# A change to a kernel

A Trainium2 kernel in raw Bass. Each change is traced through the code before it is run; then its result is given, and at the end why.

## The inputs

From the reference program:

~~~python
kernel_name = 'mk_lm_tower_d2_tok_ids512_r4_3ffe05'
~~~

The reference program's inputs, by name, type and shape:

~~~text
x: int32 [4, 1024]
itok_BS_2_50255: int32 [4, 1024]
L0_tok_weight: float32 [50257, 128]
L0_attn_A: float32 [64, 64]
L0_attn_Bm: float32 [64, 128]
L0_attn_C: float32 [128, 64]
L0_attn_gamma: float32 [128]
L0_attn_beta: float32 [128]
L0_ffn_gfc1_w: float32 [128, 128]
L0_ffn_gfc1_b: float32 [128]
L0_ffn_gfc2_w: float32 [8, 128]
L0_ffn_gfc2_b: float32 [8]
L0_ffn_W1: float32 [512, 128]
L0_ffn_b1: float32 [512]
L0_ffn_W2: float32 [128, 512]
L0_ffn_b2: float32 [128]
L0_ffn_ln_g: float32 [128]
L0_ffn_ln_b: float32 [128]
L0_ffn_tv_W1: float32 [8, 512, 128]
L0_ffn_tv_b1: float32 [8, 512]
L0_ffn_tv_W2: float32 [8, 128, 512]
L0_ffn_tv_b2: float32 [8, 128]
L0_ffn_tv_ln_g: float32 [8, 128]
L0_ffn_tv_ln_b: float32 [8, 128]
L1_attn_Wqk: float32 [128, 256]
L1_attn_bqk: float32 [256]
L1_attn_lepe_w: float32 [128, 1, 3]
L1_attn_lepe_b: float32 [128]
L1_ffn_ln1_g: float32 [128]
L1_ffn_ln1_b: float32 [128]
L1_ffn_wq: float32 [128, 128]
L1_ffn_wk: float32 [128, 128]
L1_ffn_wv: float32 [128, 128]
L1_ffn_wo: float32 [128, 128]
L1_ffn_ln2_g: float32 [128]
L1_ffn_ln2_b: float32 [128]
L1_ffn_wr: float32 [128, 64]
L1_ffn_w1: float32 [64, 128, 512]
L1_ffn_b1: float32 [64, 512]
L1_ffn_w2: float32 [64, 512, 128]
L1_ffn_b2: float32 [64, 128]
~~~

## The kernel

This version passes the check below. Parts that the changes do not touch are left out, as marked.

~~~python
from contextlib import ExitStack
import numpy as np
import concourse.bass as bass
from concourse import mybir
F32 = mybir.dt.float32
BF16 = mybir.dt.bfloat16
I32 = mybir.dt.int32
U32 = mybir.dt.uint32
ALU = mybir.AluOpType
ACT = mybir.ActivationFunctionType
AXX = mybir.AxisListType.X
P = 128
B, S, H = 4, 1024, 128
T = B * S
NT = T // P
TB = S // P
GT = 4
NG = NT // GT
GC = GT * P
EPS = 1e-5
RSQRT_MAGIC = 1597463007.0
D_STATE = 64
CHUNK = 16
NC = S // CHUNK
CLAMP = 1e6
FLT_MAX = 3.4028234e38
FFN = 512
NE0 = 8
NM = FFN // P
NH, DH = 8, 16
E1 = 64
CAP = 2 * (T * 2 // E1)
HALVES = CAP // P
ROW = H + 2
class Chain:
    def __init__(self, eng, sem):
        self.eng, self.sem, self.n = eng, sem, 0
    def step(self, ins):
        self.n += 1
        ins.then_inc(self.sem, 1)
        return ins
    def wait(self):
        self.eng.wait_ge(self.sem, self.n)
    def do(self, ins):
        self.step(ins)
        self.wait()
class Norm:
    def __init__(self, stage, tag, src, xn, banks, copy_out, ident, again=None):
# ... lines 49 to 58 left out
        self.stats_ready = stage.sem(f"{tag}_stats_ready")
        self.xn_ready = stage.sem(f"{tag}_xn_ready")
        self.turned = stage.sem(f"{tag}_turned")
        self.x_t_ready = stage.sem(f"{tag}_x_t_ready")
# ... lines 63 to 88 left out
    def rsqrt(self, dve, chain, r, var, sq):
        chain.do(dve.tensor_scalar(r.bitcast(I32), var.bitcast(I32), -0.5, RSQRT_MAGIC, ALU.mult, ALU.add))
        for _ in range(3):
            chain.do(dve.tensor_tensor(sq, r, r, ALU.mult))
            chain.do(dve.scalar_tensor_tensor(sq, sq, -0.5, var, ALU.mult, ALU.mult))
            chain.do(dve.scalar_tensor_tensor(r, sq, 1.5, r, ALU.add, ALU.mult))
    def act_apply(self, act, g):
        act.wait_ge(self.stats_ready, g + 1)
        for n in range(GT * g, GT * g + GT):
            last = act.activation(self.xn(n), self.src(n), ACT.Identity,
                                  bias=self.shift[:, n:n + 1], scale=self.rstd[:, n:n + 1])
        if self.again is not None:
            if g >= 2:
                act.wait_ge(self.turned, g - 1)
            for n in range(GT * g, GT * g + GT):
                last = act.activation(self.again(n), self.src(n), ACT.Identity,
                                      bias=self.shift2[:, n:n + 1], scale=self.rstd2[:, n:n + 1])
        last.then_inc(self.xn_ready, 1)
    def pe(self, pe, g):
        pe.wait_ge(self.xn_ready, g + 1)
        if g >= 2:
            pe.wait_ge(self.x_t_ready, g - 1)
        bank = self.banks[g % 2]
        for j in range(GT):
            last = pe.transpose(bank[:, j * P:(j + 1) * P], (self.again or self.xn)(GT * g + j), self.ident[:])
        last.then_inc(self.turned, 1)
    def act_copy(self, act, g):
        act.wait_ge(self.turned, g + 1)
        self.copy_out(act, g, self.banks[g % 2]).then_inc(self.x_t_ready, 1)
def tile_of(t):
    return lambda n: t[:, n, :]
class Stage:
    def __init__(self, nc, k, tag, recycle=False):
        self.nc, self.tag, self.ctx, self.recycle, self.sems = nc, tag, ExitStack(), recycle, []
    def __enter__(self):
        self.ctx.__enter__()
        return self
    def __exit__(self, *exc):
        if self.recycle and exc[0] is None:
            self.nc.clear_and_free_semaphores(self.sems)
            self.nc.all_engine_barrier()
        return self.ctx.__exit__(*exc)
    def sb(self, name, shape, dt):
        return self.ctx.enter_context(self.nc.sbuf_tensor(self.tag + name, shape, dt))
    def sem(self, name):
        self.sems.append(self.nc.alloc_semaphore(name=self.tag + name))
        return self.sems[-1]
def embed_and_scan(nc, d, k):
    hres = k.hres
    with Stage(nc, k, "scan_", recycle=True) as st:
        sb, sem = st.sb, st.sem
# ... lines 140 to 172 left out
        pool_chain, h1_ready = sem("pool_chain"), sem("h1_ready")
        norm = Norm(st, "n0", tile_of(hres), tile_of(e1), [k.ps[0], k.ps[1]],
                    lambda act, g, bank: act.activation(x_t[:, g * GC:(g + 1) * GC], bank[:], ACT.Copy), k.ident)
        norm2 = Norm(st, "n1", tile_of(gel), tile_of(yn), None, None, None)
        def at_pos(t, i, s):
            half = T // 2
            return t[:, s * half:(s + 1) * half].rearrange("c (m i) -> c i m", i=CHUNK)[:, i, :]
        with nc.Block() as block:
            @block.sync
            def _(sp):
                sp.dma_start(ids[:], d["ids"]).then_inc(ids_in, 16)
                for dst, src in ((k.ident[:], d["ident"]), (bm_t[:], d["bm_t"]), (c_t[:], d["c_t"]),
                                 (q_pow[:, 0, :], d["a_t"]), (p_pow[:, 0, :], d["a"]),
                                 (gamma[:], d["gamma_b"]), (beta[:], d["beta_b"])):
                    sp.dma_start(dst, src).then_inc(small_in, 16)
# ... lines 188 to 209 left out
            def _(dve):
# ... lines 211 to 226 left out
                for g in range(NG):
                    dve.wait_ge(gathered[g], 16 * 2 * GT)
                    for n in range(GT * g, GT * g + GT):
                        chain.step(dve.scalar_tensor_tensor(hres[:, n, :], e2[:, n, :], differ[:, n:n + 1],
                                                            e1[:, n, :], ALU.mult, ALU.add))
                    chain.wait()
# ... lines 233 to 256 left out
                def stats(g):
                    if g % 2 == 0:
                        dve.wait_ge(y_kept, g + 2)
                    norm2.dve(dve, chain, g)
                def scale(g):
                    dve.wait_ge(norm2.xn_ready, g + 1)
                    if g >= 2:
                        dve.wait_ge(guarded, 3 * (g - 1))
                    dve.tensor_tensor(ya[:, g % 2, :].rearrange("p (n c) -> p n c", c=H),
                                      yn[:, GT * g:GT * g + GT, :], gamma4, ALU.mult).then_inc(scaled, 1)
                def guard(g):
                    s = g % 2
                    dve.wait_ge(guarded, 3 * (g + 1))
                    chain.do(dve.tensor_tensor(known[:, s, :], yb[:, s, :], yb[:, s, :], ALU.is_equal))
                    chain.do(dve.copy_predicated(yd[:, s, :], known[:, s, :].bitcast(U32), yc[:, s, :]))
                    chain.do(dve.copy_predicated(yd[:, s, :], finite[:, s, :].bitcast(U32), yb[:, s, :]))
                    hv = hres[:, GT * g:GT * g + GT, :]
                    dve.tensor_tensor(hv, hv, yd[:, s, :].rearrange("p (n c) -> p n c", c=H), ALU.add).then_inc(h1_ready, 1)
                for g in range(NG + 2):
                    if g < NG:
# ... lines 277 to 293 left out
                def gelu(g):
                    act.wait_ge(y_done, g + 1)
                    act.activation(gel[:, GT * g:GT * g + GT, :].rearrange("p n c -> p (n c)"), k.ps[4 + g % 4][:],
                                   ACT.Gelu).then_inc(y_kept, 1)
# ... lines 298 to 353 left out
def task_ffn(nc, d, k):
    hres = k.hres
    R = P // NE0
    G1, G2 = FFN // R, H // R
    K9 = NE0 + 1
    with Stage(nc, k, "ffn_") as st:
# ... lines 360 to 399 left out
        lnb_added, h2_ready = sem("lnb_added"), sem("h2_ready")
        norm = Norm(st, "n0", tile_of(hres), tile_of(xn), [k.ps[0], k.ps[1]],
                    lambda act, g, bank: act.activation(x_t[:, g * GC:(g + 1) * GC], bank[:], ACT.Copy), k.ident)
        res = lambda n: k.ps[4 + n // GT % 4][:, n % GT * P:(n % GT + 1) * P]
# ... lines 404 to 408 left out
        with nc.Block() as block:
            @block.sync
            def _(sp):
                for dst, src in gate_loads:
                    sp.dma_start(dst, d[src]).then_inc(gate_in, 16)
                for dst, src in merge_loads:
                    sp.dma_start(dst, d[src]).then_inc(merge_in, 16)
            @block.gpsimd
            def _(pool):
                lnb4 = ln_gb[:, None, H:2 * H].to_broadcast([P, GT, H])
                pool.wait_ge(bias_kept, 2)
                for g in range(NG):
                    pool.wait_ge(norm.xn_ready, g + 1)
                    hv = hres[:, GT * g:GT * g + GT, :]
                    pool.tensor_tensor(hv, hv, lnb4, ALU.add).then_inc(lnb_added, 1)
            @block.vector
            def _(dve):
# ... lines 426 to 463 left out
                def hidden(u):
                    for m in (2, 3):
                        dve.wait_ge(hid_done, NM * u + m + 1)
                        if u >= 2:
                            dve.wait_ge(res_done, u - 1)
                        dve.tensor_scalar(hid[:, u % 2, m, :], k.ps[m][:], b1m[:, m, u // 2:u // 2 + 1], 0.0,
                                          ALU.add, ALU.max).then_inc(hid_dve, 1)
                def finish(g):
                    dve.wait_ge(norm2.xn_ready, g + 1)
                    rv = rn[:, GT * g:GT * g + GT, :]
                    hv = hres[:, GT * g:GT * g + GT, :]
                    chain.do(dve.tensor_tensor(rv, rv, lng4, ALU.mult))
                    dve.wait_ge(lnb_added, g + 1)
                    dve.tensor_tensor(hv, hv, rv, ALU.add).then_inc(h2_ready, 1)
                for u in range(NG):
                    hidden(u)
# ... lines 480 to 491 left out
                def gate(g):
                    act.wait_ge(gate_done, g + 1)
                    if g >= 2:
                        act.wait_ge(gate_summed, g - 1)
                    act.activation(gate_out[:, g % 2, :], k.ps[2 + g % 2][:], ACT.Relu, bias=gfc1_b[:, 0:1],
                                   accum_out=sums[:, g:g + 1]).then_inc(gate_summed, 1)
# ... lines 498 to 506 left out
                def hidden(u):
                    for m in (0, 1):
                        act.wait_ge(hid_done, NM * u + m + 1)
                        if u >= 2:
                            act.wait_ge(res_done, u - 1)
                        act.activation(hid[:, u % 2, m, :], k.ps[m][:], ACT.Relu,
                                       bias=b1m[:, m, u // 2:u // 2 + 1]).then_inc(hid_act, 1)
# ... lines 514 to 520 left out
            def _(pe):
                def gate(g):
                    pe.wait_ge(norm.x_t_ready, g + 1)
                    if g >= 2:
                        pe.wait_ge(gate_summed, g - 1)
                    pe.matmul(k.ps[2 + g % 2][:], gfc1_t[:], x_t[:, g * GC:(g + 1) * GC], start=True,
                              stop=True).then_inc(gate_done, 1)
# ... lines 528 to 550 left out
                pe.wait_ge(merge_kept, 2)
                for m in range(NM):
                    pe.matmul(k.ps[0][:, m * B:(m + 1) * B], tv_b1[:, m * P:(m + 1) * P], g9[:], start=True, stop=True)
                pe.matmul(k.ps[1][:, 0:2 * H], merge_w[:], tv_ln[:], start=True, stop=True).then_inc(bias_done, 1)
                pe.wait_ge(merge_kept, 8)
                pe.wait_ge(bias_kept, 2)
                def hidden(u):
                    for m in range(NM):
                        if u >= 1:
                            pe.wait_ge((hid_act, hid_dve)[m // 2], 2 * (u - 1) + m % 2 + 1)
                        pe.matmul(k.ps[m][:], w1m[:, u // 2, m * P:(m + 1) * P], x_t[:, u * GC:(u + 1) * GC],
                                  start=True, stop=True).then_inc(hid_done, 1)
                def product(u):
                    pe.wait_ge(hid_act, 2 * (u + 1))
                    pe.wait_ge(hid_dve, 2 * (u + 1))
                    if u >= 4:
                        pe.wait_ge(norm2.xn_ready, u - 3)
                    for j in range(GT):
                        n = GT * u + j
                        pe.matmul(res(n), x_t[:, n * P:(n + 1) * P], k.ident[:], start=True, stop=False)
                        pe.matmul(res(n), g9_wide[:, u // 2, :], tv_b2[:], start=False, stop=False)
                        for m in range(NM):
                            last = pe.matmul(res(n), hid[:, u % 2, m, j * P:(j + 1) * P], w2m[:, m, u // 2, :],
                                             start=False, stop=(m == NM - 1))
                    last.then_inc(res_done, 1)
                for u in range(NG + 1):
                    if u < NG:
                        hidden(u)
                    if u >= 1:
                        product(u - 1)
def linear_attention(nc, d, k):
    hres = k.hres
    BT = 2 * GC
    with Stage(nc, k, "lin_", recycle=True) as st:
        sb, sem = st.sb, st.sem
        xn = sb("xn", [P, NT, H], F32)
        x_t = sb("x_t", [P, B, S + 2], F32)
        w_qk = sb("w_qk", [P, 2 * H], F32)
        b_q = sb("b_q", [P, 1], F32)
        b_k = sb("b_k", [1, H], F32)
        ones = sb("ones", [P, P], F32)
        cos_tok, sin_tok = sb("cos_tok", [P, TB, H], F32), sb("sin_tok", [P, TB, H], F32)
        cos_feat, sin_feat = sb("cos_feat", [P, S], F32), sb("sin_feat", [P, S], F32)
        rot, rot_t = sb("rot", [P, P], F32), sb("rot_t", [P, P], F32)
        head_mask = sb("head_mask", [P, P], F32)
        head_cols = sb("head_cols", [P, NH], F32)
        lepe_w = sb("lepe_w", [P, 3], F32)
        lepe_diag = sb("lepe_diag", [P, 3, P], F32)
        lepe_b = sb("lepe_b", [P, H], F32)
        ex = sb("ex", [P, 4, GC], F32)
        rl = sb("rl", [P, 4, GC], F32)
        kk = sb("kk", [P, 2, TB, H], F32)
        k_cos, k_sin = sb("k_cos", [P, 2, TB, H], F32), sb("k_sin", [P, 2, TB, H], F32)
        qq = sb("qq", [P, 2, BT], F32)
        q_cos, q_sin = sb("q_cos", [P, 2, BT], F32), sb("q_sin", [P, 2, BT], F32)
        k_sum = sb("k_sum", [P, 2, H], F32)
        m2 = sb("m2", [P, H], F32)
        kv, kv_rot = sb("kv", [P, H], F32), sb("kv_rot", [P, H], F32)
        k_mean = sb("k_mean", [P, 1], F32)
        k_cols = sb("k_cols", [P, NH], F32)
        z = sb("z", [P, GT * NH], F32)
        mixed = sb("mixed", [P, GC], F32)
        loaded = sem("loaded")
        dve_chain, pool_chain = sem("dve_chain"), sem("pool_chain")
        pads_ready, lepe_ready, lepe_b_added = sem("pads_ready"), sem("lepe_ready"), sem("lepe_b_added")
        proj_done, elu_parts, elu_ready = sem("proj_done"), sem("elu_parts"), sem("elu_ready")
        cos_ready, sin_ready, ksum_ready = sem("cos_ready"), sem("sin_ready"), sem("ksum_ready")
        m_done, m2_kept, kv_done, kv_kept = sem("m_done"), sem("m2_kept"), sem("kv_done"), sem("kv_kept")
        kv_rot_done, kv_rot_kept = sem("kv_rot_done"), sem("kv_rot_kept")
        out_done, num_used, h3_ready = sem("out_done"), sem("num_used"), sem("h3_ready")
        def copy_out(act, g, bank):
            at = 1 + g % 2 * GC
            return act.activation(x_t[:, g // 2, at:at + GC], bank[:], ACT.Copy)
        norm = Norm(st, "n0", tile_of(hres), tile_of(xn), [k.ps[0], k.ps[1]], copy_out, k.ident)
        loads = ((w_qk[:], "w_qk"), (b_q[:], "b_q"), (b_k[:], "b_k"), (ones[:], "ones"), (cos_tok[:], "cos_tok"),
                 (sin_tok[:], "sin_tok"), (cos_feat[:], "cos_feat"), (sin_feat[:], "sin_feat"), (rot[:], "rot"),
                 (rot_t[:], "rot_t"), (head_mask[:], "head_mask"), (head_cols[:], "head_cols"),
                 (lepe_w[:], "lepe_w"), (lepe_b[:], "lepe_b"))
        UNITS = 4
        def tok(t, b, h):
            return t[:, b % 2, GT * h:GT * h + GT, :].rearrange("p n c -> p (n c)")
        with nc.Block() as block:
            @block.sync
            def _(sp):
                for dst, src in loads:
                    sp.dma_start(dst, d[src]).then_inc(loaded, 16)
                zeros_out(sp, k)
            @block.gpsimd
            def _(pool):
                pool.memset(k.xa[:], 0.0).then_inc(k.zeroed, 1)
                for b in range(B):
                    pool.memset(x_t[:, b, 0:1], 0.0).then_inc(pads_ready, 1)
                    pool.memset(x_t[:, b, S + 1:S + 2], 0.0).then_inc(pads_ready, 1)
                pool.wait_ge(loaded, 16 * len(loads))
                lepe_b4 = lepe_b[:, None, :].to_broadcast([P, GT, H])
                for g in range(NG):
                    pool.wait_ge(norm.xn_ready, g + 1)
                    hv = hres[:, GT * g:GT * g + GT, :]
                    pool.tensor_tensor(hv, hv, lepe_b4, ALU.add).then_inc(lepe_b_added, 1)
                for b in range(B):
                    for u in range(UNITS):
                        h = u % 2
                        pool.wait_ge(elu_ready, UNITS * b + u + 1)
                        if u < 2:
                            if b >= 2:
                                pool.wait_ge(m_done, b - 1)
                            pool.tensor_tensor(tok(k_sin, b, h), tok(kk, b, h),
                                               sin_tok[:, GT * h:GT * h + GT, :].rearrange("p n c -> p (n c)"),
                                               ALU.mult).then_inc(sin_ready, 1)
                        else:
                            if b >= 2:
                                pool.wait_ge(out_done, 2 * (b - 1))
                            cols = slice(h * GC, (h + 1) * GC)
                            pool.tensor_tensor(q_sin[:, b % 2, cols], qq[:, b % 2, cols], sin_feat[:, cols],
                                               ALU.mult).then_inc(sin_ready, 1)
            @block.vector
            def _(dve):
                chain = Chain(dve, dve_chain)
                norm.dve(dve, chain, 0)
                norm.dve(dve, chain, 2)
                dve.wait_ge(loaded, 16 * len(loads))
                for j in range(3):
                    dve.tensor_scalar(lepe_diag[:, j, :], k.ident[:], lepe_w[:, j:j + 1], None,
                                      ALU.mult).then_inc(lepe_ready, 1)
                def elus(b):
                    for u in range(UNITS):
                        h, n = u % 2, UNITS * b + u
                        dve.wait_ge(elu_parts, 2 * (n + 1))
                        if b >= 2:
                            dve.wait_ge(m_done if u < 2 else out_done, b - 1 if u < 2 else 2 * (b - 1))
                            dve.wait_ge(sin_ready, UNITS * (b - 2) + u + 1)
                        v = tok(kk, b, h) if u < 2 else qq[:, b % 2, h * GC:(h + 1) * GC]
                        dve.scalar_tensor_tensor(v, ex[:, n % 4, :], 1.0, rl[:, n % 4, :], ALU.min,
                                                 ALU.add).then_inc(elu_ready, 1)
                        dve.wait_ge(elu_ready, n + 1)
                        if u < 2:
                            dve.tensor_tensor(tok(k_cos, b, h), v,
                                              cos_tok[:, GT * h:GT * h + GT, :].rearrange("p n c -> p (n c)"),
                                              ALU.mult).then_inc(cos_ready, 1)
                        else:
                            cols = slice(h * GC, (h + 1) * GC)
                            dve.tensor_tensor(q_cos[:, b % 2, cols], v, cos_feat[:, cols],
                                              ALU.mult).then_inc(cos_ready, 1)
                    if b >= 2:
                        dve.wait_ge(kv_done, b - 1)
                    dve.tensor_reduce(k_sum[:, b % 2, :], kk[:, b % 2].rearrange("p n c -> p c n"), AXX,
                                      ALU.add).then_inc(ksum_ready, 1)
                def matrices(b):
                    dve.wait_ge(m_done, b + 1)
                    dve.tensor_copy(m2[:], k.ps[5][:, 0:H]).then_inc(m2_kept, 1)
                    chain.do(dve.tensor_copy(k_mean[:], k.ps[5][:, 2 * H:2 * H + 1]))
                    if b:
                        dve.wait_ge(out_done, 2 * b)
                    chain.step(dve.tensor_scalar(k_cols[:], head_cols[:], k_mean[:, 0:1], None, ALU.mult))
                    dve.wait_ge(kv_done, b + 1)
                    chain.do(dve.tensor_tensor(kv[:], k.ps[4][:, 0:H], head_mask[:], ALU.mult))
                    dve.sem_inc(kv_kept, 1)
                    dve.wait_ge(kv_rot_done, b + 1)
                    dve.tensor_copy(kv_rot[:], k.ps[5][:, H:2 * H]).then_inc(kv_rot_kept, 1)
                def outputs(g):
                    dve.wait_ge(out_done, g + 1)
                    chain.do(dve.tensor_scalar(z[:], k.ps[4][:, P:P + GT * NH], 1e-6, None, ALU.add))
                    chain.do(dve.reciprocal(z[:], z[:]))
                    chain.do(dve.tensor_tensor(mixed[:].rearrange("p (m e) -> p m e", e=DH),
                                               k.ps[6][:].rearrange("p (m e) -> p m e", e=DH),
                                               z[:, :, None].to_broadcast([P, GT * NH, DH]), ALU.mult))
                    dve.sem_inc(num_used, 1)
                    dve.wait_ge(lepe_b_added, g + 1)
                    hv = hres[:, GT * g:GT * g + GT, :].rearrange("p n c -> p (n c)")
                    chain.do(dve.tensor_tensor(hv, hv, mixed[:], ALU.add))
                    dve.tensor_tensor(hv, hv, k.ps[7][:], ALU.add).then_inc(h3_ready, 1)
                for b in range(B + 1):
                    if b + 2 < B:
                        norm.dve(dve, chain, 2 * (b + 2))
                    if b < B:
                        elus(b)
                    if b >= 1:
                        matrices(b - 1)
                        outputs(2 * b - 2)
                        outputs(2 * b - 1)
                dve.wait_ge(h3_ready, NG)
            @block.scalar
            def _(act):
                for g in (0, 1):
                    norm.act_apply(act, g)
                for g in (0, 1):
                    norm.act_copy(act, g)
                act.wait_ge(loaded, 16 * len(loads))
                for n in range(UNITS * B):
                    u = n % UNITS
                    if u == 0:
                        for g in range(n // 2 + 2, min(n // 2 + 4, NG)):
                            norm.act_apply(act, g)
                    act.wait_ge(proj_done, n + 1)
                    if n >= 4:
                        act.wait_ge(elu_ready, n - 3)
                    bias = 0.0 if u < 2 else b_q[:, 0:1]
                    act.activation(ex[:, n % 4, :], k.ps[2 + u % 2][:], ACT.Exp, bias=bias).then_inc(elu_parts, 1)
                    act.activation(rl[:, n % 4, :], k.ps[2 + u % 2][:], ACT.Relu, bias=bias).then_inc(elu_parts, 1)
                    if u == UNITS - 1:
                        for g in range(n // UNITS * 2 + 2, min(n // UNITS * 2 + 4, NG)):
                            norm.act_copy(act, g)
            @block.tensor
            def _(pe):
                for g in (0, 1):
                    norm.pe(pe, g)
                pe.wait_ge(loaded, 16 * len(loads))
                pe.wait_ge(pads_ready, 2 * B)
                pe.wait_ge(lepe_ready, 3)
                def project(b):
                    pe.wait_ge(norm.x_t_ready, 2 * b + 2)
                    for u in range(UNITS):
                        h = u % 2
                        if UNITS * b + u >= 2:
                            pe.wait_ge(elu_parts, 2 * (UNITS * b + u - 1))
                        bank = k.ps[2 + u % 2]
                        if u < 2:
                            for j in range(GT):
                                at = 1 + (GT * h + j) * P
                                out = bank[:, j * P:(j + 1) * P]
                                pe.matmul(out, ones[0:1, :], b_k[:], start=True, stop=False)
                                last = pe.matmul(out, x_t[:, b, at:at + P], w_qk[:, H:2 * H], start=False, stop=True)
                        else:
                            last = pe.matmul(bank[:], w_qk[:, 0:H], x_t[:, b, 1 + h * GC:1 + (h + 1) * GC],
                                             start=True, stop=True)
                        last.then_inc(proj_done, 1)
                def matrices(b):
                    pe.wait_ge(cos_ready, UNITS * b + 2)
                    pe.wait_ge(sin_ready, UNITS * b + 2)
                    pe.wait_ge(ksum_ready, b + 1)
                    if b:
                        pe.wait_ge(num_used, 2 * b)
                    for part, bank in ((k_cos, k.ps[4]), (k_sin, k.ps[5])):
                        for n in range(TB):
                            pe.matmul(bank[:, 0:H], part[:, b % 2, n, :], xn[:, TB * b + n, :], start=(n == 0),
                                      stop=(n == TB - 1 and part is k_sin))
                    pe.matmul(k.ps[5][:, 2 * H:2 * H + 1], k_sum[:, b % 2, :], ones[:, 0:1], start=True,
                              stop=True).then_inc(m_done, 1)
                    pe.wait_ge(m2_kept, b + 1)
                    pe.matmul(k.ps[4][:, 0:H], rot_t[:], m2[:], start=False, stop=True).then_inc(kv_done, 1)
                    pe.wait_ge(kv_kept, b + 1)
                    pe.matmul(k.ps[5][:, H:2 * H], rot[:], kv[:], start=True, stop=True).then_inc(kv_rot_done, 1)
                    pe.wait_ge(kv_rot_kept, b + 1)
                def outputs(g):
                    b, h = g // 2, g % 2
                    pe.wait_ge(cos_ready, UNITS * b + 4)
                    pe.wait_ge(sin_ready, UNITS * b + 4)
                    if g:
                        pe.wait_ge(num_used, g)
                    for j in range(GT):
                        cols = slice(h * GC + j * P, h * GC + (j + 1) * P)
                        pe.matmul(k.ps[4][:, P + j * NH:P + (j + 1) * NH], qq[:, b % 2, cols], k_cols[:], start=True, stop=True)
                        num = k.ps[6][:, j * P:(j + 1) * P]
                        pe.matmul(num, q_cos[:, b % 2, cols], kv[:], start=True, stop=False)
                        pe.matmul(num, q_sin[:, b % 2, cols], kv_rot[:], start=False, stop=True)
                    if g:
                        pe.wait_ge(h3_ready, g)
                    for j in range(GT):
                        cols = slice(h * GC + j * P, h * GC + (j + 1) * P)
                        for t in range(3):
                            last = pe.matmul(k.ps[7][:, j * P:(j + 1) * P], x_t[:, b, cols.start + t:cols.stop + t],
                                             lepe_diag[:, t, :], start=(t == 0), stop=(t == 2))
                    last.then_inc(out_done, 1)
                for b in range(B + 1):
                    if b < B:
                        project(b)
                    for g in range(2 * b + 2, min(2 * b + 4, NG)):
                        norm.pe(pe, g)
                    if b >= 1:
                        matrices(b - 1)
                        outputs(2 * b - 2)
                        outputs(2 * b - 1)
def softmax_attention(nc, d, k):
    hres = k.hres
    HG = 4
    UNITS = B * NH // HG
    STEPS = 2 * (TB // 2) * HG
    MAXES = HG * TB * 2
    AHEAD = MAXES + 12
    Q_TERMS, K_TERMS = (0, 0, 0, 1, 1, 2), (0, 1, 2, 0, 1, 0)
    ROWS = len(Q_TERMS) * DH
    SLOTS, P_SLOTS = 3, 8
    LAST = UNITS * STEPS
    GROUPS = LAST // HG
    terms_dram = nc.dram_tensor("terms_dram", (2, B, 3, H, S), BF16).ap()
    max_dram = nc.dram_tensor("max_dram", (UNITS, 3, HG, S), BF16).ap()
    with Stage(nc, k, "att_") as st:
        sb, sem = st.sb, st.sem
        xa = k.xa
        x1 = sb("x1", [P, 2, GT, H], F32)
        x_t = sb("x_t", [P, T], F32)
        att = x_t[:].rearrange("p (n c) -> p n c", c=H)
        w_q, w_k, w_v, w_o = (sb(n, [P, H], F32) for n in ("w_q", "w_k", "w_v", "w_o"))
        ln_g, ln_b = sb("ln_g", [P, 1], F32), sb("ln_b", [P, 1], F32)
        ident16 = sb("ident16", [P, P], BF16)
        vv = sb("vv", [P, NT, NH, 2 * DH], F32)
        terms = sb("terms", [P, 4, 3, GC], BF16)
        rest = sb("rest", [P, 4, GC], F32)
        q6 = sb("q6", [P, SLOTS, HG, S], BF16)
        k6 = sb("k6", [P, SLOTS, HG, S], BF16)
        probs = sb("probs", [P, P_SLOTS, 2 * GC], F32)
        maxes = sb("maxes", [P, 2, MAXES], F32)
        row_max = sb("row_max", [P, 2, MAXES // 2], F32)
        max_terms = sb("max_terms", [P, 3, MAXES // 2], BF16)
        max_rows = sb("max_rows", [3 * MAXES // 2, P], BF16)
        mixed = sb("mixed", [P, GC], F32)
        r_sum = sb("r_sum", [P, GT, HG], F32)
        att_t = sb("att_t", [P, 2, GC], F32)
        loaded, v_set, ones_set = sem("loaded"), sem("v_set"), sem("ones_set")
        dve_chain = sem("dve_chain")
        qk_done, v_done, v_kept = sem("qk_done"), sem("v_done"), sem("v_kept")
        term1, rest1, term2, term3 = sem("term1"), sem("rest1"), sem("term2"), sem("term3")
        terms_out = [sem(f"terms_out{i}") for i in range(4)]
        qk_in = [sem(f"qk_in{i}") for i in range(SLOTS)]
        max_in = [sem(f"max_in{i}") for i in range(SLOTS)]
        tile_scored, bank_freed = sem("tile_scored"), sem("bank_freed")
        max_split, max_turned, max_out = sem("max_split"), sem("max_turned"), sem("max_out")
        scored, exp_done, pv_done = sem("scored"), sem("exp_done"), sem("pv_done")
        mixed_kept, mixed_turned = sem("mixed_kept"), sem("mixed_turned")
        att_turned, att_t_ready, wo_done, h4_ready = sem("att_turned"), sem("att_t_ready"), sem("wo_done"), sem("h4_ready")
        norm = Norm(st, "n0", tile_of(hres), tile_of(xa), [k.ps[0], k.ps[1]],
                    lambda act, g, bank: act.activation(x_t[:, g * GC:(g + 1) * GC], bank[:], ACT.Identity,
                                                        bias=ln_b[:, 0:1], scale=ln_g[:, 0:1]), k.ident,
                    again=lambda n: x1[:, n // GT % 2, n % GT, :])
        loads = ((w_q[:], "w_q"), (w_k[:], "w_k"), (w_v[:], "w_v"), (w_o[:], "w_o"), (ln_g[:], "ln1_g"),
                 (ln_b[:], "ln1_b"))
        def step_of(t):
            u, s = divmod(t, STEPS)
            return u, s // (STEPS // 2), s // HG % (TB // 2), s % HG
        def max_of(i):
            u, r = divmod(i, MAXES)
            return u, r // (2 * TB), r // 2 % TB, r % 2
        def maxes_at(t):
            if t < 0:
                return range(AHEAD)
            return range(min(AHEAD + 2 * t, UNITS * MAXES), min(AHEAD + 2 * t + 2, UNITS * MAXES))
        PV_LAG, KEEP_LAG, TURN_LAG = 5, 8, 9
        def group_at(t, lag):
            n = t - lag
            return n // HG if n >= 0 and n % HG == 0 and n // HG < GROUPS else None
        def output_at(t, lag):
            g = group_at(t, lag)
            return None if g is None or g % (TB // 2) != TB // 2 - 1 else g // (TB // 2)
        SPARE = (4, 5, 7)
        stream, use_of = {}, {}
        def use(t, kind, x):
            stream[t].append((len(use_of), kind, x))
            use_of[kind, x] = len(use_of)
        for t in range(-1, LAST + TURN_LAG):
            stream[t] = []
            for i in maxes_at(t):
                use(t, "max", i)
                if i >= MAXES and i % MAXES == 3:
                    use(t, "turn_max", i // MAXES - 1)
                if i == UNITS * MAXES - 1:
                    use(t, "turn_max", UNITS - 1)
            if output_at(t, TURN_LAG) is not None:
                use(t, "turn", output_at(t, TURN_LAG))
        def spare_bank(n):
            return k.ps[SPARE[n % len(SPARE)]]
        with nc.Block() as block:
            @block.sync
            def _(sp):
                for dst, src in loads:
                    sp.dma_start(dst, d[src]).then_inc(loaded, 16)
                for n in range(2 * NG):
# ... lines 917 to 922 left out
                def load(u):
                    b, hg, slot = u // 2, u % 2, u % SLOTS
                    if u >= SLOTS:
                        sp.wait_ge(scored, STEPS * (u - SLOTS + 1))
                    for j, (dst, order) in enumerate(((q6, Q_TERMS), (k6, K_TERMS))):
                        for r, term in enumerate(order):
                            src = terms_dram[j, b, term, hg * HG * DH:(hg + 1) * HG * DH, :].rearrange(
                                "(h e) s -> e h s", e=DH)
                            sp.dma_start(dst[r * DH:(r + 1) * DH, slot], src).then_inc(qk_in[slot], 16)
                def max_rows_in(u):
                    sp.wait_ge(bank_freed, use_of["turn_max", u] + 1)
                    sp.dma_start(max_dram[u].rearrange("t h (n p) -> (t h n) p", p=P), max_rows[:]).then_inc(max_out, 16)
                    sp.wait_ge(max_out, 16 * (u + 1))
                    sp.dma_start(q6[ROWS:ROWS + 3, u % SLOTS], max_dram[u]).then_inc(max_in[u % SLOTS], 16)
# ... lines 937 to 945 left out
            def _(pool):
                pool.memset(vv[:], 0.0).then_inc(v_set, 1)
                pool.wait_ge(v_set, 1)
                pool.memset(vv[:, :, :, DH:DH + 1], 1.0).then_inc(v_set, 1)
                for n in range(2 * NG):
                    pool.wait_ge(term2, n + 1)
                    if n >= 4:
                        pool.wait_ge(terms_out[n % 4], 16 * (n // 4))
                    pool.tensor_tensor(terms[:, n % 4, 2, :], rest[:, n % 4, :], terms[:, n % 4, 1, :],
                                       ALU.subtract).then_inc(term3, 1)
            @block.vector
            def _(dve):
                chain = Chain(dve, dve_chain)
                dve.tensor_copy(ident16[:], k.ident[:]).then_inc(ones_set, 1)
                def split(g):
                    for n in (2 * g, 2 * g + 1):
                        dve.wait_ge(term1, n + 1)
                        if n >= 4:
                            dve.wait_ge(term3, n - 3)
                        dve.tensor_tensor(rest[:, n % 4, :], k.ps[2 + n % 2][:], terms[:, n % 4, 0, :],
                                          ALU.subtract).then_inc(rest1, 1)
                    dve.wait_ge(v_done, g + 1)
                    dve.wait_ge(v_set, 2)
                    dve.tensor_copy(vv[:, GT * g:GT * g + GT, :, 0:DH].rearrange("p n h e -> p (n h) e"),
                                    k.ps[4 + g % 2][:].rearrange("p (m e) -> p m e", e=DH)).then_inc(v_kept, 1)
# ... lines 971 to 978 left out
                def tile_max(n, i):
                    u, _, _, _ = max_of(i)
                    dve.wait_ge(tile_scored, i + 1)
                    dve.reduce_max(maxes[:, u % 2, i % MAXES:i % MAXES + 1], spare_bank(n)[:], AXX).then_inc(bank_freed, 1)
                def split_max(u):
                    dve.wait_ge(bank_freed, use_of["max", MAXES * (u + 1) - 1] + 1)
                    pair = maxes[:, u % 2, :].rearrange("p (m t) -> p m t", t=2)
                    m, r = row_max[:, 0, :], row_max[:, 1, :]
                    chain.do(dve.tensor_tensor(m, pair[:, :, 0], pair[:, :, 1], ALU.max))
                    if u:
                        dve.wait_ge(max_turned, u)
                    chain.do(dve.tensor_scalar(max_terms[:, 0, :], m, -1.0, None, ALU.mult))
                    chain.do(dve.scalar_tensor_tensor(r, m, -1.0, max_terms[:, 0, :], ALU.mult, ALU.subtract))
                    chain.do(dve.tensor_copy(max_terms[:, 1, :], r))
                    dve.tensor_tensor(max_terms[:, 2, :], r, max_terms[:, 1, :], ALU.subtract).then_inc(max_split, 1)
                def keep_max(n, u):
                    dve.wait_ge(max_turned, u + 1)
                    if u:
                        dve.wait_ge(max_out, 16 * u)
                    dve.tensor_copy(max_rows[:], spare_bank(n)[0:3 * MAXES // 2, 0:P // 2].bitcast(BF16)).then_inc(bank_freed, 1)
# ... lines 999 to 1018 left out
                for g in range(NG):
                    dve.wait_ge(wo_done, g + 1)
                    hv = xa[:, GT * g:GT * g + GT, :].rearrange("p n c -> p (n c)")
                    dve.tensor_tensor(hv, hv, k.ps[2 + g % 2][:], ALU.add).then_inc(h4_ready, 1)
                dve.wait_ge(h4_ready, NG)
            @block.scalar
# ... lines 1025 to 1027 left out
                def split(g):
                    for n in (2 * g, 2 * g + 1):
                        act.wait_ge(qk_done, n + 1)
                        if n >= 4:
                            act.wait_ge(terms_out[n % 4], 16 * (n // 4))
                        act.activation(terms[:, n % 4, 0, :], k.ps[2 + n % 2][:], ACT.Copy).then_inc(term1, 1)
                    for n in (2 * g, 2 * g + 1):
                        act.wait_ge(rest1, n + 1)
                        act.activation(terms[:, n % 4, 1, :], rest[:, n % 4, :], ACT.Copy).then_inc(term2, 1)
# ... lines 1037 to 1064 left out
                def project(g):
                    pe.wait_ge(norm.x_t_ready, g + 1)
                    for j, w in enumerate((w_q, w_k)):
                        if g:
                            pe.wait_ge(rest1, 2 * g - 1 + j)
                        pe.matmul(k.ps[2 + j][:], w[:], x_t[:, g * GC:(g + 1) * GC], start=True,
                                  stop=True).then_inc(qk_done, 1)
                    if g >= 2:
                        pe.wait_ge(v_kept, g - 1)
                    for j in range(GT):
                        n = GT * g + j
                        last = pe.matmul(k.ps[4 + g % 2][:, j * P:(j + 1) * P], x_t[:, n * P:(n + 1) * P], w_v[:],
                                         start=True, stop=True)
                    last.then_inc(v_done, 1)
# ... lines 1079 to 1085 left out
                def take_bank(n):
                    if n >= len(SPARE):
                        pe.wait_ge(bank_freed, n - len(SPARE) + 1)
                    return spare_bank(n)
                def first_pass(n, i):
                    u, h, qt, half = max_of(i)
                    slot = u % SLOTS
                    if i % MAXES == 0:
                        pe.wait_ge(qk_in[slot], 16 * 12 * (u // SLOTS + 1))
                    pe.matmul(take_bank(n)[:], q6[0:ROWS, slot, h, qt * P:(qt + 1) * P],
                              k6[0:ROWS, slot, h, half * GC:(half + 1) * GC], start=True,
                              stop=True).then_inc(tile_scored, 1)
                def turn_max(n, u):
                    pe.wait_ge(max_split, u + 1)
                    pe.wait_ge(ones_set, 1)
                    pe.transpose(take_bank(n)[0:3 * MAXES // 2, 0:P // 2].bitcast(BF16),
                                 max_terms[:].rearrange("p t m -> p (t m)"), ident16[:]).then_inc(max_turned, 1)
# ... lines 1103 to 1128 left out
                def turn(n, o):
                    pe.wait_ge(mixed_kept, o + 1)
                    bank = take_bank(n)
                    for j in range(GT):
                        last = pe.transpose(bank[:, j * P:(j + 1) * P], mixed[:, j * P:(j + 1) * P], k.ident[:])
                    last.then_inc(mixed_turned, 1)
# ... lines 1135 to 1149 left out
                def out_proj(g):
                    pe.wait_ge(att_t_ready, g + 1)
                    if g >= 2:
                        pe.wait_ge(h4_ready, g - 1)
                    for j in range(GT):
                        last = pe.matmul(k.ps[2 + g % 2][:, j * P:(j + 1) * P], att_t[:, g % 2, j * P:(j + 1) * P],
                                         w_o[:], start=True, stop=True)
                    last.then_inc(wo_done, 1)
# ... lines 1158 to 1166 left out
def experts(nc, d, k, out):
    hres, xa = k.hres, k.xa
    A = 2 * NT
    SLOT_ROWS = E1 * CAP
    FAR = float(SLOT_ROWS)
    buf, y_dram = k.buf, k.y_dram
    RT = 512 // E1
    W_SLOTS, X_SLOTS = 16, 8
    W_LAG = 6
    BITS = 16
    WORDS = E1 // BITS
    with Stage(nc, k, "rt_") as st:
# ... lines 1179 to 1185 left out
        def load_weights(sp, e):
            s = e % W_SLOTS
            sp.dma_start(w1[:, s], d["moe_w1"][e]).then_inc(w_in[s], 16)
            sp.dma_start(w2[:, s].rearrange("p m c -> p (m c)"), d["moe_w2"][e]).then_inc(w_in[s], 16)
            sp.dma_start(b2[:, s], d["moe_b2"][e:e + 1, :].to_broadcast([P, H])).then_inc(w_in[s], 16)
# ... lines 1191 to 1203 left out
            before = sb("before", [P, P], BF16)
# ... lines 1205 to 1236 left out
                def _(sp):
                    for dst, src in loads:
                        sp.dma_start(dst, d[src]).then_inc(loaded, 16)
                    for e in range(W_SLOTS):
                        load_weights(sp, e)
# ... lines 1242 to 1268 left out
                    def scale(g):
                        dve.wait_ge(norm.turned, g + 1)
                        v = x2[:, GT * g:GT * g + GT, :]
                        dve.tensor_tensor(v, v, g4, ALU.mult).then_inc(scaled, 1)
                    def choose(j):
                        dve.wait_ge(logit_kept, j + 1)
                        for n in range(RT * j, RT * j + RT):
                            chain.step(dve.max(top[:, n, :], logit[:, n, :]))
                        chain.wait()
                        for n in range(RT * j, RT * j + RT):
                            chain.step(dve.max_index(top_at[:, n, :], top[:, n, :], logit[:, n, :]))
# ... lines 1280 to 1349 left out
                    def logits(act, j):
                        act.wait_ge(logit_done, j + 1)
                        act.activation(logit[:, RT * j:RT * j + RT, :].rearrange("p n e -> p (n e)"), k.ps[2 + j][:],
                                       ACT.Copy).then_inc(logit_kept, 1)
# ... lines 1354 to 1367 left out
                    def places(j):
                        pe.wait_ge(logit_kept, j + 1)
                        pe.wait_ge(hot_ready, j + 1)
                        tiles = slice(RT * j, RT * j + RT)
                        pe.matmul(k.ps[2 + j][:], before[:], both[:, 0, tiles, :].rearrange("p n e -> p (n e)"),
                                  start=True, stop=False)
                        pe.matmul(k.ps[2 + j][:], ones16[:], both[:, 1, tiles, :].rearrange("p n e -> p (n e)"),
                                  start=False, stop=True).then_inc(prefix_done, 1)
# ... lines 1376 to 1389 left out
        with Stage(nc, k, "moe_") as st3:
# ... lines 1391 to 1409 left out
            def load_masks(eng):
                return [eng.value_load(mask[0:1, i:i + 1], min_val=0, max_val=2 ** BITS - 1) for i in range(WORDS)]
            def has_second(masks, e):
                return (masks[e // BITS] & (1 << e % BITS)) > 0
            def load_results(eng, g):
                for i in range(X_SLOTS):
                    eng.wait_ge(y_out[i], 16 * E1 // X_SLOTS)
                eng.wait_ge(second_out, E1)
                src = y_dram[2 * GC * g:2 * GC * (g + 1), :].rearrange("(n p c) h -> p n (c h)", p=P, c=2)
                eng.dma_start(y_got[:, GT * g:GT * g + GT].rearrange("p n c h -> p n (c h)"), src).then_inc(got[g], 16)
            with nc.Block() as block:
                @block.sync
                def _(sp):
# ... lines 1423 to 1440 left out
                    for g in range(NG):
                        sp.wait_ge(summed, g + 1)
                        sp.dma_start(out[g * GC:(g + 1) * GC, :].rearrange("(n p) c -> p n c", p=P),
                                     hres[:, GT * g:GT * g + GT, :]).then_inc(stored, 16)
                    sp.wait_ge(stored, 16 * NG)
                @block.gpsimd
# ... lines 1447 to 1454 left out
                        def write(t, done):
                            at = dest[:, e % (2 * X_SLOTS), t:t + 1]
                            pool.indirect_dma_start(y_dram, bass.IndirectOffsetOnAxis(ap=at, axis=0), ye[:, s, t, :],
                                                    None, bounds_check=2 * T - 1,
                                                    oob_is_err=False).then_inc(done, 16)
# ... lines 1460 to 1466 left out
                def _(dve):
                    dve.memset(xe[:], 0.0).then_inc(xe_set, 1)
                    chain = Chain(dve, dve_chain)
                    for e in range(E1 + 2):
# ... lines 1471 to 1481 left out
                        if e >= 2:
# ... lines 1483 to 1487 left out
                            dve.tensor_tensor(ye[:, f % X_SLOTS], k.ps[6 + f % 2][:, 0:CAP].rearrange("p (t c) -> p t c", c=H),
                                              b2[:, f % W_SLOTS, None, :].to_broadcast([P, HALVES, H]),
                                              ALU.add).then_inc(y_kept, 1)
                    chain.do(dve.tensor_tensor(hres[:], hres[:], xa[:], ALU.add))
                    for g in range(NG):
                        dve.wait_ge(got[g], 16)
                        for c in range(2):
                            for n in range(GT * g, GT * g + GT):
                                chain.step(dve.scalar_tensor_tensor(hres[:, n, :], y_got[:, n, c, :], gate[:, n, c:c + 1],
                                                                    hres[:, n, :], ALU.mult, ALU.add))
                            chain.wait()
                        dve.sem_inc(summed, 1)
                @block.scalar
                def _(act):
                    act.wait_ge(b1_in, 16)
                    for e in range(E1):
                        for m in range(NM):
                            act.wait_ge(hid_done, NM * e + m // 2 * 2 + 2)
                            if e >= 2:
                                act.wait_ge(y_done, e - 1)
                            bank = k.ps[2 + 2 * (e % 2) + m // 2]
                            act.activation(he[:, e % 2, m, :], bank[:, m % 2 * CAP:(m % 2 + 1) * CAP],
                                           ACT.Gelu_apprx_tanh, bias=b1[:, e, m:m + 1]).then_inc(hid_kept, 1)
                    for g in range(1, NG, 2):
                        load_results(act, g)
# ... lines 1513 to 1515 left out
                    def turn(e):
                        pe.wait_ge(x_in[e % X_SLOTS], 16 * (e // X_SLOTS + 1))
                        if e >= 2:
                            pe.wait_ge(x_kept, e - 1)
                        for t in range(HALVES):
                            last = pe.transpose(k.ps[e % 2][:, t * P:(t + 1) * P], xe[:, e % X_SLOTS, t, 0:H], k.ident[:])
                        last.then_inc(turned, 1)
                    def up(e, halves):
                        for m in range(NM):
                            if e >= 2:
                                pe.wait_ge(hid_kept, NM * (e - 2) + m // 2 * 2 + 2)
                            bank = k.ps[2 + 2 * (e % 2) + m // 2]
                            pe.matmul(bank[:, m % 2 * CAP:m % 2 * CAP + halves * P], w1[:, e % W_SLOTS, m * P:(m + 1) * P],
                                      xe_t[:, e % 2, 0:halves * P], start=True, stop=True).then_inc(hid_done, 1)
                    def down(e, halves):
                        for t in range(halves):
                            for m in range(NM):
                                last = pe.matmul(k.ps[6 + e % 2][:, t * P:(t + 1) * P], he[:, e % 2, m, t * P:(t + 1) * P],
                                                 w2[:, e % W_SLOTS, m, :], start=(m == 0), stop=(m == NM - 1))
                        last.then_inc(y_done, 1)
# ... lines 1536 to 1553 left out
def zeros_out(sp, k):
    zeros = k.xa[:].rearrange("p n c -> p (n c)")
    sp.wait_ge(k.zeroed, 1)
    for dram, cols in ((k.buf, E1 * CAP * ROW // P), (k.y_dram, 2 * T * H // P)):
        flat = dram.rearrange("(p r) c -> p (r c)", p=P)
        for c0 in range(0, cols, NT * H):
            width = min(NT * H, cols - c0)
            sp.dma_start(flat[:, c0:c0 + width], zeros[:, 0:width]).then_inc(k.buf_cleared, 16)
class Keep:
    CLEARS = -(-E1 * CAP * ROW // (T * H)) + 2 * T * H // (T * H)
STAGES = [embed_and_scan, task_ffn, linear_attention, softmax_attention]
def build(nc, d, out, stages=None, last=True):
    with ExitStack() as ctx:
        k = Keep()
        k.ctx = ctx
        k.hres = ctx.enter_context(nc.sbuf_tensor("hres", [P, NT, H], F32))
        k.ident = ctx.enter_context(nc.sbuf_tensor("ident", [P, P], F32))
        k.xa = ctx.enter_context(nc.sbuf_tensor("xa", [P, NT, H], F32))
        k.psum = ctx.enter_context(nc.psum_tensor("psum", [P, 8 * 512], F32))
        k.ps = [k.psum[:, 512 * i:512 * i + 512] for i in range(8)]
        k.stored = ctx.enter_context(nc.semaphore("stored"))
        k.zeroed = ctx.enter_context(nc.semaphore("zeroed"))
        k.buf_cleared = ctx.enter_context(nc.semaphore("buf_cleared"))
        k.buf = nc.dram_tensor("buf_dram", (E1 * CAP, ROW), F32).ap()
        k.y_dram = nc.dram_tensor("y_dram", (2 * T, H), F32).ap()
# ... lines 1579 to 1584 left out
        with nc.Block() as block:
            @block.sync
            def _(sp):
                sp.dma_start(out.rearrange("(n p) c -> p n c", p=P), k.hres[:]).then_inc(stored, 16)
                sp.wait_ge(stored, 16)
def layout(inp):
# ... lines 1591 to 1607 left out
    a.update({
# ... lines 1609 to 1612 left out
        "delta": c(np.tile(np.eye(R, dtype=np.float32), (NE0, 1))),
# ... lines 1614 to 1621 left out
    angle = np.tile(np.concatenate([freqs, freqs], -1), (1, NH))
# ... lines 1623 to 1653 left out
def kernel(**inputs):
    import concourse.bacc as _bacc
    from concourse.bass_utils import run_bass_kernel_spmd as _run
    nc = _bacc.Bacc("TRN2", target_bir_lowering=False, num_devices=1)
    arrays = layout(inputs)
    d = {n: nc.dram_tensor("in_" + n, a.shape, mybir.dt.from_np(a.dtype), kind="ExternalInput").ap() for n, a in arrays.items()}
    out = nc.dram_tensor("out", (T, H), F32, kind="ExternalOutput").ap()
    build(nc, d, out)
    r = _run(nc, [{"in_" + n: a for n, a in arrays.items()}], core_ids=[0])
    return r.results[0]["out"].reshape(B, S, H)
~~~

## The check

Each version is built for the chip and then run in the instruction-level simulator with its race detector on. The run must end, and the outputs must be finite and agree with the reference within bounds. A version can fail by a data race, a semaphore race, a deadlock, NaN or inf, wrong values, a read of memory that it has not written, or a refusal by the build. The simulator fills memory that was never written with NaN and refuses most reads of bytes that still belong to an earlier tile.

## Change 1, to the kernel above

~~~diff
--- before.py
+++ after.py
@@ -643,11 +643,11 @@
                     pool.memset(x_t[:, b, S + 1:S + 2], 0.0).then_inc(pads_ready, 1)
                 pool.wait_ge(loaded, 16 * len(loads))
                 lepe_b4 = lepe_b[:, None, :].to_broadcast([P, GT, H])
-                for g in range(NG):
-                    pool.wait_ge(norm.xn_ready, g + 1)
-                    hv = hres[:, GT * g:GT * g + GT, :]
-                    pool.tensor_tensor(hv, hv, lepe_b4, ALU.add).then_inc(lepe_b_added, 1)
                 for b in range(B):
+                    for g in (2 * b, 2 * b + 1):
+                        pool.wait_ge(norm.xn_ready, g + 1)
+                        hv = hres[:, GT * g:GT * g + GT, :]
+                        pool.tensor_tensor(hv, hv, lepe_b4, ALU.add).then_inc(lepe_b_added, 1)
                     for u in range(UNITS):
                         h = u % 2
                         pool.wait_ge(elu_ready, UNITS * b + u + 1)
@@ -814,11 +814,12 @@
                 for b in range(B + 1):
                     if b < B:
                         project(b)
+                    if b >= 1:
+                        matrices(b - 1)
+                        outputs(2 * b - 2)
                     for g in range(2 * b + 2, min(2 * b + 4, NG)):
                         norm.pe(pe, g)
                     if b >= 1:
-                        matrices(b - 1)
-                        outputs(2 * b - 2)
                         outputs(2 * b - 1)
 def softmax_attention(nc, d, k):
     hres = k.hres
~~~

### Trace

1. Hunk 1 (`linear_attention`, gpsimd): the add of `lepe_b4` into `hres` moves from one loop over g=0..7 into the b loop, two groups per b ahead of the four units. It touches `norm.xn_ready`, `lepe_b_added`, `hres`. Hunk 2 (tensor): `matrices(b-1)` and `outputs(2b-2)` now precede `norm.pe` of groups 2b+2 and 2b+3; `outputs(2b-1)` stays last. It touches ps[0], ps[1], ps[4] to ps[7], `turned`, `m_done`, `kv_done`, `out_done`.

2. Pool values. b=0 waits `xn_ready` 1, 2, then `elu_ready` 1..4; b=1 waits 3, 4, then 5..8; b=2 waits 5, 6; b=3 waits 7, 8. `lepe_b_added` still climbs 1..8 in group order, so `dve.wait_ge(lepe_b_added, g + 1)` means the same group as before. All its increments come from Pool.

3. Can the add hit `hres` while the norm still reads it? `act_apply` waits `stats_ready` and increments `xn_ready` on its last activation. Pool waits for g+1 of it, the same guard as earlier. DVE adds into group g only after `lepe_b_added` g+1. Later stats and applies read other groups.

4. PE order now: b=0: project(0), norm 2, 3. b=1: project(1), matrices(0), outputs(0), norm 4, 5, outputs(1). b=2: project(2), matrices(1), outputs(2), norm 6, 7, outputs(3). b=3: project(3), matrices(2), outputs(4), outputs(5). b=4: matrices(3), outputs(6), outputs(7).

5. Does matrices(0) now wait on something behind norm 4, 5? ACT copies 4, 5 after n=7 and applies 6, 7 only at n=8. Under the old Pool loop, `sin_ready` needed `xn_ready` 8, which would need `turned` 6, behind matrices(0): a cycle. With hunk 1, Pool at b=0 needs only `xn_ready` 2, and `sin_ready` 4 follows from `elu_ready` 4. The two hunks together open that cycle.

6. DVE at b=1: norm(6), elus(1), matrices(0). elus(1) needs `elu_parts` 16, from ACT n=4..7. These need `proj_done` 8 (project(1), already issued) and `elu_ready` up to 4. The apply of 4, 5 at n=4 needs stats made by `norm.dve(4)` at DVE b=0. So m2, kv and kv_rot get kept, matrices(0) finishes, and outputs(0) needs `cos_ready` 4 and `sin_ready` 4, both reached. The body of `Norm.dve` is left out; its waits are not guessed at.

7. norm.pe(4) needs `xn_ready` 5 (ACT n=4) and `x_t_ready` 3 (copies 2, 3 after n=3); norm.pe(5) needs `x_t_ready` 4. Both are met. outputs(1) then needs `num_used` 1 and `h3_ready` 1, from DVE outputs(0), which needs `lepe_b_added` 1.

8. Middle trip b=2. project(2) waits `x_t_ready` 6: turned 5, 6 lie in PE b=1. matrices(1) needs `sin_ready` 6: Pool b=1 needs `xn_ready` 4 only. `ksum_ready` 2 and `num_used` 2 come from DVE b=1. DVE elus(2), ahead of its matrices(1), needs ACT n=8..11, `m_done` 1, `out_done` 2, `sin_ready` 1..4, `kv_done` 1; all precede. ACT applies 6, 7 at n=8 without PE. norm 6, 7 then feed the copies after n=11.

9. Last trips. project(3) waits `x_t_ready` 8, with norm 6, 7 in PE b=2. DVE elus(3) needs ACT n=12..15, `m_done` 2, `out_done` 4: outputs(3) closes PE b=2. Pool b=2 q units wait `out_done` 2, b=3 waits `m_done` 2 and `out_done` 4. matrices(3) needs `sin_ready` 14, from Pool b=3 behind `xn_ready` 8. No wait points back.

10. PSUM: do the moved transposes disturb an open accumulation? They write ps[0] and ps[1]. The Trainium skill's PSUM page confines what `first_mm` clears to the written bank and quadrants. The kv group in ps[4] runs from matrices through `start=False` as before, and outputs still follow it. Reuse of ps[0] is held by `x_t_ready` g-1.

11. SBUF: copies 4, 5 write `x_t[:, 2]` while outputs(1) reads `x_t[:, 0]`; disjoint. `k_sin` and `q_sin` slot reuse keeps `m_done` b-1 and `out_done` 2(b-1). The rewrite of kk and qq keeps the `sin_ready` wait. At stage end, the final `sin_ready` is waited by PE and `lepe_b_added` 8 by DVE.

12. Weighing: no race or operand change appears. The riskiest point is matrices(0) waiting `sin_ready` 2 before norm 4, 5; it is closed by the Pool loop `for g in (2 * b, 2 * b + 1)`, which asks only `xn_ready` 2 first. The forecast is a pass.

Verdict before the run: it passes the check (chance of passing: 94 in 100).

### Result

The version passed the check.

## Why change 1 passed

A near version deadlocked:

~~~text
DeadlockException: Deadlock detected!
simulate(): machine quiescent with 29 timeline(s) still parked — deadlock:
  core 0 I-2538: parked on SemWait { wait: SyncWait { sync_type: semaphore, id: 151, ant_name: Some("lin_n0_xn_ready"), wait_mode: sem_ge_imm, wait_value: Some(7), wait_reg: None }, receive_overhead_ns: 35 }
  core 0 I-2786: parked on SemWait { wait: SyncWait { sync_type: semaphore, id: 141, ant_name: Some("lin_m_done"), wait_mode: sem_ge_imm, wait_value: Some(1), wait_reg: None }, receive_overhead_ns: 7 }
[cut]
~~~

From that version to this one:

~~~diff
--- before.py
+++ after.py
@@ -644,9 +644,9 @@
                 pool.wait_ge(loaded, 16 * len(loads))
                 lepe_b4 = lepe_b[:, None, :].to_broadcast([P, GT, H])
-                for g in range(NG):
-                    pool.wait_ge(norm.xn_ready, g + 1)
-                    hv = hres[:, GT * g:GT * g + GT, :]
-                    pool.tensor_tensor(hv, hv, lepe_b4, ALU.add).then_inc(lepe_b_added, 1)
                 for b in range(B):
+                    for g in (2 * b, 2 * b + 1):
+                        pool.wait_ge(norm.xn_ready, g + 1)
+                        hv = hres[:, GT * g:GT * g + GT, :]
+                        pool.tensor_tensor(hv, hv, lepe_b4, ALU.add).then_inc(lepe_b_added, 1)
                     for u in range(UNITS):
                         h = u % 2
~~~

The rule comes from the code: a wait is met only if its increment does not sit behind that same wait. The tight place is `matrices(0)` on PE. It now precedes `norm.pe` of groups 4 and 5, and it waits `sin_ready` 2.

In this version Pool reaches the first `sin_ready` after `for g in (2 * b, 2 * b + 1)`, so it needs only `xn_ready` 1 and 2 and then `elu_ready` 1. PE can finish `matrices(0)` and `outputs(0)`, then turn groups 4 and 5.

The near version kept `for g in range(NG)` ahead of all units. There `xn_ready` 7 comes from `act_apply(6)` at n=8. ACT reaches n=8 only after `act_copy(4)` and `act_copy(5)`, which wait `turned` 5 and 6. Those stand behind `matrices(0)`, which waits for Pool's `sin_ready`.

The message agrees. I-2538 waits `lin_n0_xn_ready` 7, likely Pool. I-2786 waits `lin_m_done` 1, likely DVE in `matrices(0)`. It names no engines and is cut, so ACT's and PE's stops are likely.

In the original kernel the same Pool loop was safe because `norm.pe(pe, g)` came before `matrices(b - 1)`. The simulator pass proves nothing about the chip, where this version was not run.

The trace in hindsight. The forecast was right. Step 5 decided it: it found that the old Pool loop would close a cycle through `turned` and that the per-b loop opens it.

Step 8 is false in "ACT applies 6, 7 at n=8 without PE": `act_apply(6)` names no PE semaphore, but n=8 is reached only after `act_copy(4)` and `act_copy(5)`, which wait `turned` 5 and 6. PE b=1 supplies both, so the conclusion stands.

The other counts hold on recount, among them `elu_parts` 16, `sin_ready` 6 and 14, and `out_done` 4. Step 6 left the body of `Norm.dve` open; the clean run settles that its waits close no cycle in the simulator.

To carry over. When PE transposes are moved behind work that waits on Pool, check whether Pool first waits for normalised groups that ACT reaches only after copying those same transposes. If a paired edit splits the Pool loop, trace the first batch with both edits applied.
